# A change to a kernel

A Trainium2 kernel in raw Bass. Each change is traced through the code before it is run; then its result is given, and at the end why.

## The inputs

From the reference program:

~~~python
kernel_name = 'mk_adj_resnorm_d4_adj_r2_585aa7'
~~~

The reference program's inputs, by name, type and shape:

~~~text
x: float32 [128, 128, 128]
adj: float32 [128, 128, 128]
nodemask: float32 [128, 128]
L1_gnn_weight: float32 [5, 128, 128]
L1_gnn_w_ih: float32 [384, 128]
L1_gnn_w_hh: float32 [384, 128]
L1_gnn_b_ih: float32 [384]
L1_gnn_b_hh: float32 [384]
L2_gnn_W: float32 [128, 128]
L2_gnn_b: float32 [128]
L3_gnn_W_rel: float32 [128, 128]
L3_gnn_b_rel: float32 [128]
L3_gnn_W_root: float32 [128, 128]
L3_gnn_ln_gamma: float32 [128]
L3_gnn_ln_beta: float32 [128]
~~~

## The kernel

This version passes the check below. Parts that the changes do not touch are left out, as marked.

~~~python
from contextlib import ExitStack
import concourse.bass as bass
from concourse import mybir
F32 = mybir.dt.float32
F16 = mybir.dt.float16
I32 = mybir.dt.int32
ALU = mybir.AluOpType
ACT = mybir.ActivationFunctionType
AX = mybir.AxisListType
P = 128
C = 4
G = 4
W = C * P
BG = G * C
EPS = 1e-5
TINY_SQ = 1e-30
ATANH_MAX = 1.0 - 1e-7
BALL_MAX = 1.0 - 0.004
SERIES_BELOW = 0.25
SCALE_EXP = 8
PRE_IN, PRE_ART, PRE_XT, PRE_MM, PRE_BALL, PRE_V, PRE_LN, PRE_X1, PRE_X1T = 0, 4, 6, 7, 11, 12, 16, 17, 19
PRE_DINV = 10
POST_V2, POST_LN2, POST_X2, POST_X2T, POST_H, POST_Y = 0, 4, 6, 7, 8, 9
POST_LN3, POST_X3, POST_H3, POST_AGG, POST_CONV, POST_LN4, POST_OUT = 13, 15, 16, 17, 19, 23, 25
ART_STEPS = 22
BALL_STEPS = 5
LN_STEPS = 9
LN3_STEPS = 13
def build(nc, x, adj, nodemask, weight, w_ih, w_hh, b_ih, b_hh, w2, b2, w_rel, b_rel, w_root, gamma, beta, out):
    NB = x.shape[0] // BG
    L = weight.shape[0]
    S = L * G
    SN = S - G
    LOOP0, LOOP1 = 2, NB - 2
    with ExitStack() as ctx:
        def sb(name, shape, dt=F32):
            return ctx.enter_context(nc.sbuf_tensor(name, shape, dt))
        def pb(name, dt=F32):
            return ctx.enter_context(nc.psum_tensor(name, [P, 2048 // mybir.dt.size(dt)], dt))
        def sem(name):
            return ctx.enter_context(nc.semaphore(name))
        def sems(name, n):
            return [sem(f"{name}{i}") for i in range(n)]
        ident = sb("ident", [P, P])
        ident16 = sb("ident16", [P, P], F16)
# ... lines 46 to 54 left out
        down = sb("down", [P, 3])
        bi = sb("bi", [P, 3])
        bh = sb("bh", [P, 3])
        bias_rz = sb("bias_rz", [P, 3])
# ... lines 59 to 94 left out
        n_st = sb("n_st", [P, G, 2, C, P], F16)
        h_st = sb("h_st", [P, G, W])
        hh_st = sb("hh_st", [P, G, W], F16)
        hl_st = sb("hl_st", [P, G, W], F16)
        agg_hi = sb("agg_hi", [P, 2, W], F16)
        agg_lo = sb("agg_lo", [P, 2, W], F16)
        r_s = sb("r_s", [P, 2, W])
        z_s = sb("z_s", [P, 2, W])
        t_s = sb("t_s", [P, 2, W])
        c_s = sb("c_s", [P, 2, W])
        d_s = sb("d_s", [P, 2, W])
# ... lines 106 to 122 left out
        p_hn, p_r, p_in, p_z, p_agg = (pb(f"p_{n}") for n in ("hn", "r", "in", "z", "agg"))
        p_nt = pb("p_nt", F16)
# ... lines 125 to 151 left out
        def ge(eng, s, value):
            if not isinstance(value, int) or value > 0:
                eng.wait_ge(s, value)
        def live(batch):
            return not isinstance(batch, int) or 0 <= batch < NB
        def due(b, t, first, ahead):
            for g in range(G):
                if (first + g) % S == t:
                    batch = b + ahead - (first + g) // S
                    if live(batch):
                        yield batch, g
        def due_batch(b, t, first, ahead):
            batch = b + ahead - first // S
            return [batch] if first % S == t and live(batch) else []
        def earlier(b, t, back):
            batch, slot = (b, t - back) if t >= back else (b - 1, t - back + S)
            return [(batch, slot)] if live(batch) else []
        def following(b, t):
            batch, slot = (b, t + 1) if t < S - 1 else (b + 1, 0)
            return [(batch, slot)] if live(batch) else []
        def run(eng, slot):
            for b in range(-1, LOOP0):
                for t in range(S):
                    slot(b, t)
            with eng.Fori(LOOP0, LOOP1) as b:
                for t in range(S):
                    slot(b, t)
            for b in range(LOOP1, NB + 2):
                for t in range(S):
                    slot(b, t)
        def graphs(row):
            return row[:, :].unsqueeze(1).broadcast_to([P, C, P])
        def columns(small, g):
            return small[:, C * g:C * g + C].unsqueeze(2).broadcast_to([P, C, P])
        def col(small, g, c):
            return small[:, C * g + c:C * g + c + 1]
        RSTD, SHIFT, VAR = 6, 7, 5
        def ln_dve(dve, st, ln, step, steps, batch, st_done):
            me, mo, qe, qo = st[:, :, 1], st[:, :, 4], st[:, :, 2], st[:, :, 5]
            ge(dve, st_done, G * batch + G)
            dve.tensor_tensor(ln[:, 0], me, mo, ALU.add).then_inc(step, 1)
            dve.tensor_tensor(ln[:, 1], me, mo, ALU.subtract).then_inc(step, 1)
            dve.tensor_tensor(ln[:, 2], qe, qo, ALU.add).then_inc(step, 1)
            ge(dve, step, steps * batch + 2)
            dve.tensor_tensor(ln[:, 3], ln[:, 1], ln[:, 1], ALU.mult).then_inc(step, 1)
            ge(dve, step, steps * batch + 4)
            dve.scalar_tensor_tensor(out=ln[:, 4], in0=ln[:, 3], scalar=P / 4.0, in1=ln[:, 2],
                                     op0=ALU.mult, op1=ALU.add).then_inc(step, 1)
            ge(dve, step, steps * batch + 5)
            dve.tensor_scalar(ln[:, VAR], ln[:, 4], 1.0 / P, None, ALU.mult).then_inc(step, 1)
            ge(dve, step, steps * batch + 6)
            dve.tensor_scalar(ln[:, 8], ln[:, VAR], EPS, None, ALU.add).then_inc(step, 1)
        def ln_pool(pool, ln, step, steps, batch, after=7):
            ge(pool, step, steps * batch + after)
            pool.tensor_tensor(ln[:, RSTD], ln[:, 8], half16[:, 1], ALU.pow).then_inc(step, 1)
        def ln_shift(dve, ln, step, steps, batch):
            ge(dve, step, steps * batch + steps - 1)
            dve.scalar_tensor_tensor(out=ln[:, SHIFT], in0=ln[:, 0], scalar=-0.5, in1=ln[:, RSTD],
                                     op0=ALU.mult, op1=ALU.mult).then_inc(step, 1)
        SET_MASK, SET_W2, SET_V = 4, 5, 9
        block = ctx.enter_context(nc.Block())
        @block.sync
        def _(sp):
            def load_x(at, g):
                src = x[bass.ds(at, C), :, :].rearrange("c n d -> n c d")
                sp.dma_start(x_in[:, g], src).then_inc(x_loaded[g], 16)
            def load_adj(at, g):
                src = adj[bass.ds(at, C), :, :].rearrange("c i j -> i c j")
                sp.dma_start(adj_in[:, g], src).then_inc(adj_loaded[g], 16)
# ... lines 221 to 223 left out
            loads = [
                (w_ih_n[:, :, :], w_ih.rearrange("(k p) c -> p k c", p=P)),
                (weight_n[:, :, :], weight.rearrange("l d c -> d l c")),
                (w_hh_n[:, :, :], w_hh.rearrange("(k p) c -> p k c", p=P)),
                (bi[:, :], b_ih.rearrange("(k p) -> p k", p=P)),
                (bh[:, :], b_hh.rearrange("(k p) -> p k", p=P)),
                (mask_n[:, :], nodemask),
# ... lines 231 to 240 left out
            def counts(*values):
                return [v if isinstance(v, int) else sp.compute_val(v) for v in values]
            def slot(b, t):
                for q, g in due(b, t, POST_OUT, -1):
                    at, rows = counts(q * BG + C * g, G * q + g + 1)
                    ge(sp, out_ready, rows)
                    dst = out[bass.ds(at, C), :, :].rearrange("c n d -> n c d")
                    sp.dma_start(dst, v4[:, g]).then_inc(out_stored[g], 16)
                if t == 5 and live(b):
                    at, read = counts(b * BG, G * b)
                    ge(sp, s_set_act, SET_MASK)
                    ge(sp, v2_done, read)
                    sp.dma_start(mask_post[:, :], maskT[:, bass.ds(at, BG)]).then_inc(mask_in, 16)
                    for g in range(G):
                        x1_there, = counts(G * b + g + 1)
                        ge(sp, x1_ready, x1_there)
                        sp.dma_start(x1_post[:, g], x1_pre[:, g]).then_inc(x1_post_in[g], 16)
                if t >= S - G - 1 and t < S - 1 and live(b + 2):
                    g = t - (S - G - 1)
                    at, read = counts((b + 2) * BG + C * g, G * (b + 1) + g + 1)
                    ge(sp, v1_done, read)
                    load_x(at, g)
                if t >= S - G:
                    g = t - (S - G)
                    if live(b + 2):
                        at, read = counts((b + 2) * BG + C * g, G * (b + 1) + g + 1)
                        ge(sp, linked_ready, read)
                        load_adj(at, g)
                    if live(b):
                        read, there = counts(G * (b - 1) + g + 1, 16 * (b + 1))
                        ge(sp, agg3_ps, read)
                        ge(sp, adjT_mid_in[g], there)
                        sp.dma_start(adjT_post[:, g], adjT_mid[:, g]).then_inc(adjT_post_in[g], 16)
                    if live(b + 1):
                        moved, there = counts(16 * (b + 1), G * (b + 1) + g + 1)
                        ge(sp, adjT_post_in[g], moved)
                        ge(sp, adjT_ready, there)
                        sp.dma_start(adjT_mid[:, g], adjT_pre[:, g]).then_inc(adjT_mid_in[g], 16)
# ... lines 279 to 282 left out
        def _(pool):
            pool.memset(ident[:, :], 0.0).then_inc(s_const, 1)
            pool.memset(ident16[:, :], 0.0).then_inc(s_const, 1)
            pool.memset(offdiag[:, :], 1.0).then_inc(s_const, 1)
            pool.memset(half16[:, 0], 0.5).then_inc(s_const, 1)
            pool.memset(half16[:, 1], -0.5).then_inc(s_const, 1)
            pool.wait_ge(s_const, 5)
            for tile, fill in ((ident, 1.0), (ident16, 1.0), (offdiag, 0.0)):
                pool.affine_select(out=tile[:, :], in_=tile[:, :], compare_op=ALU.not_equal, fill=fill, base=0,
                                   pattern=[[-1, P]], channel_multiplier=1).then_inc(s_const, 1)
            pool.wait_ge(s_const, 8)
            def slot(b, t):
                for m, u in earlier(b, t, 1):
                    h_old = h_first if u < G else h_st
                    ge(pool, cand_ready, S * m + u + 1)
                    pool.tensor_tensor(d_s[:, u % 2], h_old[:, u % G], c_s[:, u % 2], ALU.subtract).then_inc(d_ready, 1)
                for q, g in due(b, t, POST_H, -1):
                    ge(pool, dinv_post_done, q + 1)
                    ge(pool, h2b_done, G * q + g + 1)
                    pool.tensor_tensor(h2[:, g % 2], h2[:, g % 2], columns(dinv_post, g), ALU.mult)\
                        .then_inc(h2s_ready, 1)
                for q in due_batch(b, t, POST_LN2 + 1, -1):
                    ln_pool(pool, ln2, ln2_step, LN_STEPS, q)
                for q in due_batch(b, t, POST_LN3 + 1, -1):
                    pool.tensor_tensor(ln3[:, 10], ln3[:, 9], half16[:, 1], ALU.pow).then_inc(ln3_step, 1)
                for q in due_batch(b, t, POST_LN4 + 1, -1):
                    ln_pool(pool, ln4, ln4_step, LN_STEPS, q)
                for p in due_batch(b, t, PRE_LN + 1, 1):
                    ln_pool(pool, ln1, ln1_step, LN_STEPS, p)
                for p in due_batch(b, t, PRE_DINV, 1):
                    ge(pool, degree_done, G * p + G)
                    ge(pool, dinv_mid_done, p)
                    pool.tensor_tensor(dinv_pre[:, :], degree[:, :], half16[:, 1], ALU.pow).then_inc(dinv_pre_done, 1)
                for p, g in due(b, t, PRE_X1 + 1, 1):
                    ge(pool, n_first_hi, G * p + g + 1)
                    pool.tensor_tensor(n_first[:, g, 1], x1_pre[:, g], n_first[:, g, 0], ALU.subtract)\
                        .then_inc(n_first_lo, 1)
                for p, g in due(b, t, PRE_X1T, 1):
                    ge(pool, hh_first_ready, G * p + g + 1)
                    pool.tensor_tensor(hl_first[:, g], h_first[:, g], hh_first[:, g], ALU.subtract)\
                        .then_inc(hl_first_ready, 1)
                for m, u in earlier(b, t, 1):
                    if u < SN:
                        ge(pool, hh_ready, SN * m + u + 1)
                        pool.tensor_tensor(hl_st[:, u % G], h_st[:, u % G], hh_st[:, u % G], ALU.subtract)\
                            .then_inc(hl_ready, 1)
                for p, g in due(b, t, PRE_IN, 1):
                    ge(pool, adj_loaded[g], 16 * (p + 1))
                    ge(pool, degree_done, G * p + g - 1)
                    pool.tensor_tensor(adj_off[:, g % 2], adj_in[:, g], graphs(offdiag), ALU.mult)\
                        .then_inc(adj_off_done, 1)
                for p, g in due(b, t, PRE_XT, 1):
                    ge(pool, art_step, ART_STEPS * (p + 1))
                    ge(pool, sup_ps, G * p + g - 1)
                    pool.tensor_tensor(x_tan[:, g % 2], x_in[:, g], columns(tan_scale, g), ALU.mult)\
                        .then_inc(x_tan_ready, 1)
                for q, g in due(b, t, POST_H3, -1):
                    ge(pool, h3g_done, G * q + g + 1)
                    pool.tensor_tensor(h3[:, g % 2], h3[:, g % 2], graphs(beta_row), ALU.add).then_inc(h3_ready, 1)
                for p in due_batch(b, t, PRE_ART, 1):
                    ge(pool, art_step, ART_STEPS * p + 1)
                    pool.tensor_tensor(art[:, 1], art[:, 0], half16[:, 0], ALU.pow).then_inc(art_step, 1)
                for p in due_batch(b, t, PRE_BALL, 1):
                    ge(pool, ball_step, BALL_STEPS * p + 1)
                    pool.tensor_tensor(ball[:, 1], ball[:, 0], half16[:, 0], ALU.pow).then_inc(ball_step, 1)
                for q in due_batch(b, t, POST_LN3, -1):
                    ln_pool(pool, ln3, ln3_step, LN3_STEPS, q, 10)
            run(pool, slot)
        @block.scalar
        def _(act):
            act.wait_ge(s_set_pe, 1)
            act.activation(w_ihT[:, :, :].rearrange("p k c -> p (k c)"), p_hn[:, 0:3 * P], ACT.Copy).then_inc(s_set_act, 1)
            act.wait_ge(s_set_pe, 2)
            act.activation(weightT[:, 0:W], p_r[:, :], ACT.Copy).then_inc(s_set_act, 1)
            act.wait_ge(s_set_pe, 3)
            act.activation(weightT[:, W:L * P], p_in[:, 0:L * P - W], ACT.Copy).then_inc(s_set_act, 1)
            act.wait_ge(s_set_pe, 4)
            act.activation(maskT[:, :], p_z[:, 0:P], ACT.Copy).then_inc(s_set_act, 1)
            act.wait_ge(s_set_pe, 5)
            act.activation(w2T[:, :], p_z[:, P:2 * P], ACT.Copy).then_inc(s_set_act, 1)
            for k in range(3):
                act.wait_ge(s_set_pe, 6 + k)
                act.activation(vT[:, k, 0:W], (p_hn, p_r, p_in)[k][:, :], ACT.Copy).then_inc(s_set_act, 1)
            act.wait_ge(s_set_pe, 9)
            act.activation(vT[:, :, W:L * P], p_agg[:, 0:3 * P].rearrange("p (k c) -> p k c", k=3), ACT.Copy)\
                .then_inc(s_set_act, 1)
            for l in range(L + 1):
                act.wait_ge(s_set_pe, 10 + l)
                hi = v_hi[:, l] if l < L else u_hi[:, :, :]
                act.activation(hi, (p_a, p_b)[l % 2][:, 0:3 * P].rearrange("p (k c) -> p k c", k=3), ACT.Copy)\
                    .then_inc(s_set_act, 1)
            def apply(dst, src, ln, g, done):
                for c in range(C):
                    last = act.activation(dst[:, g, c], src[:, g, c], ACT.Identity, bias=col(ln[:, SHIFT], g, c),
                                          scale=col(ln[:, RSTD], g, c))
                last.then_inc(done, 1)
            def slot(b, t):
                for m, u in following(b, t):
                    ge(act, agg_ps, S * m + u + 1)
                    act.activation(agg_hi[:, u % 2], p_agg[:, :], ACT.Copy).then_inc(agg_hi_ready, 1)
                for p, g in due(b, t, PRE_X1T, 1):
                    ge(act, x1T_ps, G * p + g + 1)
                    act.activation(h_first[:, g], p_a[:, :], ACT.Copy).then_inc(h_first_ready, 1)
                    act.activation(hh_first[:, g], p_a[:, :], ACT.Copy).then_inc(hh_first_ready, 1)
                for p, g in due(b, t, PRE_MM, 1):
                    ge(act, sup_ps, G * p + g + 1)
                    act.activation(v1[:, g], p_a[:, :].rearrange("p (c d) -> p c d", c=C), ACT.Copy)\
                        .then_inc(sup_ready, 1)
                for p in due_batch(b, t, PRE_BALL + 1, 1):
                    ge(act, ball_step, BALL_STEPS * p + 2)
                    act.activation(ball[:, 2], ball[:, 1], ACT.Tanh).then_inc(ball_step, 1)
                if live(b):
                    ge(act, gates_ps, 4 * (S * b + t) + 2)
                    act.activation(r_s[:, t % 2], p_r[:, :], ACT.Sigmoid, bias=bias_rz[:, 0:1], scale=down[:, 0:1])\
                        .then_inc(r_ready, 1)
                for m, u in earlier(b, t, 1):
                    if u < SN:
                        ge(act, h_done, S * m + u + 1)
                        act.activation(hh_st[:, u % G], h_st[:, u % G], ACT.Copy).then_inc(hh_ready, 1)
                if live(b):
                    ge(act, gates_ps, 4 * (S * b + t) + 4)
                    act.activation(z_s[:, t % 2], p_z[:, :], ACT.Sigmoid, bias=bias_rz[:, 1:2], scale=down[:, 1:2])\
                        .then_inc(z_ready, 1)
                    ge(act, t2_done, S * b + t + 1)
                    act.activation(c_s[:, t % 2], t_s[:, t % 2], ACT.Tanh, bias=bi[:, 2:3], scale=down[:, 2:3])\
                        .then_inc(cand_ready, 1)
                for p in due_batch(b, t, PRE_ART + 1, 1):
                    ge(act, art_step, ART_STEPS * p + 7)
                    act.activation(art[:, 8], art[:, 7], ACT.Ln).then_inc(art_ln_done, 1)
                for q, g in due(b, t, POST_X2, -1):
                    ge(act, ln2_step, LN_STEPS * (q + 1))
                    apply(res, res, ln2, g, x2_ready)
                for q, g in due(b, t, POST_X3, -1):
                    ge(act, ln3_step, LN3_STEPS * (q + 1))
                    apply(res, res, ln3, g, x3_ready)
                for p, g in due(b, t, PRE_X1, 1):
                    ge(act, ln1_step, LN_STEPS * (p + 1))
                    ge(act, x1_post_in[g], 16 * p)
                    apply(x1_pre, v1, ln1, g, x1_ready)
                    ge(act, x1_ready, G * p + g + 1)
                    act.activation(n_first[:, g, 0], x1_pre[:, g], ACT.Copy).then_inc(n_first_hi, 1)
                for p, g in due(b, t, PRE_IN, 1):
                    ge(act, x_loaded[g], 16 * (p + 1))
# ... lines 426 to 438 left out
                for p, g in due(b, t, PRE_IN, 1):
                    ge(act, adjT_ps, G * p + g + 1)
                    ge(act, adjT_mid_in[g], 16 * p)
                    act.activation(adjT_pre[:, g].rearrange("p c i -> p (c i)"), p_a[:, :], ACT.Copy)\
                        .then_inc(adjT_ready, 1)
                for q, g in due(b, t, POST_X2T, -1):
                    ge(act, x2T_ps, G * q + g + 1)
                    ge(act, h2_ps, G * q + g - 1)
                    act.activation(x2T[:, g % 2], p_b[:, :], ACT.Copy).then_inc(x2T_ready, 1)
                for q, g in due(b, t, POST_AGG, -1):
                    ge(act, h3T_ps, G * q + g + 1)
                    ge(act, conv_ps, G * q + g - 1)
                    act.activation(h3T[:, g % 2], p_a[:, :], ACT.Copy).then_inc(h3T_ready, 1)
                    ge(act, agg3_ps, G * q + g + 1)
                    act.activation(agg3[:, g % 2], p_b[:, :], ACT.Copy).then_inc(agg3_ready, 1)
            run(act, slot)
        @block.vector
        def _(dve):
# ... lines 457 to 466 left out
            dve.wait_ge(s_set_dve, 4)
            down_i, up_i = down[:, :].bitcast(I32), up[:, :].bitcast(I32)
            dve.tensor_scalar(down_i, up_i, 0x7F800000, None, ALU.bitwise_and).then_inc(s_set_dve, 1)
            dve.wait_ge(s_set_dve, 5)
            dve.tensor_scalar(up_i, down_i, -1.0, float((254 + SCALE_EXP) << 23), ALU.mult, ALU.add).then_inc(s_set_dve, 1)
            dve.wait_ge(s_set_dve, 6)
            dve.tensor_scalar(down_i, up_i, -1.0, float(254 << 23), ALU.mult, ALU.add).then_inc(s_set_dve, 1)
            for k in range(3):
                dve.tensor_scalar(vT[:, k], vT[:, k], up[:, k:k + 1], None, ALU.mult).then_inc(s_set_dve, 1)
                dve.tensor_scalar(w_hh_n[:, k], w_hh_n[:, k], up[:, k:k + 1], None, ALU.mult).then_inc(s_set_dve, 1)
            dve.wait_ge(s_w[3], 16)
            dve.wait_ge(s_w[4], 16)
            dve.tensor_tensor(bias_rz[:, :], bi[:, :], bh[:, :], ALU.add).then_inc(s_set_dve, 1)
            dve.tensor_tensor(bias_hn[:, :], bh[:, 2:3], up[:, 2:3], ALU.mult).then_inc(s_set_dve, 1)
            for l in range(L + 1):
                dve.wait_ge(s_set_act, 10 + l)
                hi, lo = (v_hi[:, l], v_lo[:, l]) if l < L else (u_hi[:, :, :], u_lo[:, :, :])
                dve.tensor_tensor(lo, (p_a, p_b)[l % 2][:, 0:3 * P].rearrange("p (k c) -> p k c", k=3), hi, ALU.subtract)\
                    .then_inc(s_set_dve, 1)
            def bn(src, g, st, done, src_done, value):
                ge(dve, src_done, value)
                for c in range(C):
                    last = dve.bn_stats(st[:, C * g + c], src[:, g, c])
                last.then_inc(done, 1)
            def art_steps(p):
                k0 = ART_STEPS * p
                def ts(dst, src, wait, a, c_, oa, ob=ALU.bypass):
                    ge(dve, art_step, k0 + wait)
                    dve.tensor_scalar(dst, src, a, c_, oa, ob).then_inc(art_step, 1)
                def tt(dst, i0, i1, wait, op):
                    ge(dve, art_step, k0 + wait)
                    dve.tensor_tensor(dst, i0, i1, op).then_inc(art_step, 1)
                return k0, ts, tt
            def slot(b, t):
                n = S * b + t
                for m, u in earlier(b, t, 1):
                    ge(dve, z_ready, S * m + u + 1)
                    ge(dve, d_ready, S * m + u + 1)
                    dve.tensor_tensor(d_s[:, u % 2], z_s[:, u % 2], d_s[:, u % 2], ALU.mult).then_inc(zd_done, 1)
                    ge(dve, zd_done, S * m + u + 1)
                    if u < G:
                        ge(dve, hT_ps, G * (m - 1) + u + 1)
                    dve.tensor_tensor(h_st[:, u % G], c_s[:, u % 2], d_s[:, u % 2], ALU.add).then_inc(h_done, 1)
                for m, u in following(b, t):
                    ge(dve, agg_hi_ready, S * m + u + 1)
                    dve.tensor_tensor(agg_lo[:, u % 2], p_agg[:, :], agg_hi[:, u % 2], ALU.subtract)\
                        .then_inc(agg_lo_ready, 1)
                for q, g in due(b, t, POST_H, -1):
                    ge(dve, h2_ps, G * q + g + 1)
                    ge(dve, y_ps, G * q + g - 1)
                    dve.tensor_tensor(h2[:, g % 2], p_b[:, :].rearrange("p (c d) -> p c d", c=C), graphs(b2_row), ALU.add)\
                        .then_inc(h2b_done, 1)
                for q, g in due(b, t, POST_CONV, -1):
                    ge(dve, conv_ps, G * q + g + 1)
                    ge(dve, out_stored[g], 16 * q)
                    dve.tensor_tensor(v4[:, g], p_b[:, :].rearrange("p (c d) -> p c d", c=C), graphs(b_rel_row),
                                      ALU.add).then_inc(conv_done, 1)
                for p in due_batch(b, t, PRE_ART + 2, 1):
                    k0, ts, tt = art_steps(p)
                    ge(dve, art_ln_done, p + 1)
                    ge(dve, art_step, k0 + 18)
                    dve.scalar_tensor_tensor(out=art[:, 9], in0=art[:, 8], scalar=0.5, in1=art[:, 6],
                                             op0=ALU.mult, op1=ALU.mult).then_inc(art_step, 1)
                    tt(art[:, 11], art[:, 5], art[:, 9], 19, ALU.subtract)
                    tt(art[:, 11], art[:, 11], art[:, 10], 20, ALU.mult)
                    tt(tan_scale[:, :], art[:, 11], art[:, 9], 21, ALU.add)
                if live(b):
                    ge(dve, r_ready, n + 1)
                    dve.scalar_tensor_tensor(out=t_s[:, t % 2], in0=p_hn[:, :], scalar=bias_hn[:, 0:1],
                                             in1=r_s[:, t % 2], op0=ALU.add, op1=ALU.mult).then_inc(t_done, 1)
                    if 2 <= t < SN + 2:
                        u = t - 2
                        ge(dve, nt_ps, SN * b + u + 1)
                        dve.tensor_copy(n_st[:, u % G].rearrange("p s c d -> p (s c d)"), p_nt[:, :]).then_inc(n_ready, 1)
                    ge(dve, gates_ps, 4 * n + 3)
                    ge(dve, t_done, n + 1)
                    dve.tensor_tensor(t_s[:, t % 2], p_in[:, :], t_s[:, t % 2], ALU.add).then_inc(t2_done, 1)
                for q in due_batch(b, t, POST_LN2 + 1, -1):
                    ln_shift(dve, ln2, ln2_step, LN_STEPS, q)
                for q in due_batch(b, t, POST_LN4 + 1, -1):
                    ln_shift(dve, ln4, ln4_step, LN_STEPS, q)
                for p in due_batch(b, t, PRE_LN + 1, 1):
                    ln_shift(dve, ln1, ln1_step, LN_STEPS, p)
                for q in due_batch(b, t, POST_LN3 + 1, -1):
                    ln_shift(dve, ln3, ln3_step, LN3_STEPS, q)
                for p in due_batch(b, t, PRE_ART + 1, 1):
                    k0, ts, tt = art_steps(p)
                    ts(art[:, 2], art[:, 1], 2, ATANH_MAX, None, ALU.min)
                    ts(art[:, 3], art[:, 2], 3, 1.0, None, ALU.add)
                    ts(art[:, 4], art[:, 2], 4, -1.0, 1.0, ALU.mult, ALU.add)
                    ge(dve, art_step, k0 + 5)
                    dve.reciprocal(art[:, 5], art[:, 4]).then_inc(art_step, 1)
                    tt(art[:, 7], art[:, 3], art[:, 5], 6, ALU.mult)
                    ge(dve, art_step, k0 + 7)
                    dve.reciprocal(art[:, 6], art[:, 1]).then_inc(art_step, 1)
                    tt(art[:, 3], art[:, 2], art[:, 2], 8, ALU.mult)
                    ts(art[:, 4], art[:, 3], 9, 1.0 / 15, None, ALU.mult)
                    for i, k in enumerate((13, 11, 9, 7, 5, 3)):
                        ge(dve, art_step, k0 + 10 + i)
                        dve.scalar_tensor_tensor(out=art[:, 4], in0=art[:, 4], scalar=1.0 / k, in1=art[:, 3],
                                                 op0=ALU.add, op1=ALU.mult).then_inc(art_step, 1)
                    ts(art[:, 5], art[:, 4], 16, 1.0, None, ALU.add)
                    ts(art[:, 10], art[:, 2], 17, SERIES_BELOW, None, ALU.is_lt)
                for p in due_batch(b, t, PRE_BALL + 1, 1):
# ... lines 571 to 574 left out
                    dve.scalar_tensor_tensor(out=ball[:, 3], in0=ball[:, 2], scalar=BALL_MAX, in1=ball[:, 3],
                                             op0=ALU.min, op1=ALU.mult).then_inc(ball_step, 1)
                for p, g in due(b, t, PRE_V, 1):
                    ge(dve, ball_step, BALL_STEPS * (p + 1))
                    for c in range(C):
                        last = dve.scalar_tensor_tensor(out=v1[:, g, c], in0=v1[:, g, c], scalar=col(ball[:, 3], g, c),
                                                        in1=x_in[:, g, c], op0=ALU.mult, op1=ALU.add)
                    last.then_inc(v1_done, 1)
                    bn(v1, g, st1, st1_done, v1_done, G * p + g + 1)
                for q, g in due(b, t, POST_H3, -1):
                    ge(dve, x3_ready, G * q + g + 1)
                    ge(dve, agg3_ps, G * q + g - 1)
                    for c in range(C):
                        last = dve.scalar_tensor_tensor(out=h3[:, g % 2, c], in0=res[:, g, c], scalar=col(ln3[:, 10], g, c),
                                                        in1=gamma_row[:, :], op0=ALU.mult, op1=ALU.mult)
                    last.then_inc(h3g_done, 1)
                for q, g in due(b, t, POST_OUT, -1):
                    ge(dve, ln4_step, LN_STEPS * (q + 1))
                    for c in range(C):
                        last = dve.tensor_scalar(v4[:, g, c], v4[:, g, c], col(ln4[:, RSTD], g, c),
                                                 col(ln4[:, SHIFT], g, c), ALU.mult, ALU.add)
                    last.then_inc(out_ready, 1)
                if t == PRE_ART - 1:
                    if live(b - 1):
                        ge(dve, dinv_mid_done, b)
                        ge(dve, v3_done, G * (b - 1))
                        dve.tensor_copy(dinv_post[:, :], dinv_mid[:, :])\
                            .then_inc(dinv_post_done, 1)
                    if live(b):
                        ge(dve, dinv_pre_done, b + 1)
                        ge(dve, dinv_post_done, b)
# ... lines 606 to 613 left out
                for q in due_batch(b, t, POST_LN3, -1):
# ... lines 615 to 618 left out
                    ge(dve, ln3_step, k0 + 8)
                    dve.tensor_tensor(ln3[:, 9], ln3[:, 9], ln3[:, VAR], ALU.mult).then_inc(ln3_step, 1)
                    ge(dve, ln3_step, k0 + 9)
                    dve.tensor_scalar(ln3[:, 9], ln3[:, 9], EPS, None, ALU.add).then_inc(ln3_step, 1)
                for p in due_batch(b, t, PRE_ART, 1):
                    ge(dve, sumsq_done, G * p + G)
# ... lines 625 to 640 left out
                for q, g in due(b, t, POST_CONV, -1):
                    ge(dve, relu_ready, G * q + g + 1)
                    dve.scalar_tensor_tensor(out=v4[:, g], in0=res[:, g], scalar=2.0, in1=v4[:, g],
                                             op0=ALU.mult, op1=ALU.add).then_inc(v4_done, 1)
                    bn(v4, g, st4, st4_done, v4_done, G * q + g + 1)
                for q, g in due(b, t, POST_Y, -1):
# ... lines 647 to 665 left out
        def _(pe):
            def turn(dst, src, n, identity=ident):
                for k in range(n):
                    last = pe.transpose(dst[:, P * k:P * k + P], src(k), identity[:, :])
                return last
            pe.wait_ge(s_const, 8)
            pe.wait_ge(s_w[0], 16)
            turn(p_hn, lambda k: w_ih_n[:, k], 3).then_inc(s_set_pe, 1)
            pe.wait_ge(s_w[1], 16)
            turn(p_r, lambda k: weight_n[:, k], C).then_inc(s_set_pe, 1)
            turn(p_in, lambda k: weight_n[:, C + k], L - C).then_inc(s_set_pe, 1)
            pe.wait_ge(s_w[5], 16)
            turn(p_z, lambda k: mask_n[:, :], 1).then_inc(s_set_pe, 1)
            pe.wait_ge(s_w[6], 16)
            pe.wait_ge(s_set_act, SET_MASK)
            turn(p_z[:, P:2 * P], lambda k: w2_n[:, :], 1).then_inc(s_set_pe, 1)
            pe.wait_ge(s_set_act, SET_W2)
            for k in range(3):
                pe.matmul((p_hn, p_r, p_in)[k][:, :], w_ihT[:, k], weightT[:, 0:W], start=True, stop=True)\
                    .then_inc(s_set_pe, 1)
            for k in range(3):
                last = pe.matmul(p_agg[:, P * k:P * k + P], w_ihT[:, k], weightT[:, W:L * P], start=True, stop=True)
            last.then_inc(s_set_pe, 1)
            pe.wait_ge(s_set_dve, 13)
            for l in range(L + 1):
                if l >= 2:
                    pe.wait_ge(s_set_dve, 15 + l - 1)
                src = (lambda k: vT[:, k, P * l:P * l + P]) if l < L else (lambda k: w_hh_n[:, k])
                turn((p_a, p_b)[l % 2], src, 3).then_inc(s_set_pe, 1)
            pe.wait_ge(s_set_dve, 15 + L + 1)
            for k in range(8, 13):
# ... lines 697 to 699 left out
            def claim(b, bank):
                if reader[bank]:
                    s, per, off, c = reader[bank]
                    ge(pe, s, per * (b + off) + c)
            def read_by(b, bank, s, batch_off, g):
                reader[bank] = (s, G, batch_off, g + 1)
            def next_iteration():
                for k, v in reader.items():
                    if v:
                        reader[k] = (v[0], v[1], v[2] - 1, v[3])
            def split3(bank, hi, lo, xh, xl, start, stop, before_lo=None):
                pe.matmul(bank[:, :], hi, xh, start=start, stop=False)
                pe.matmul(bank[:, :], lo, xh, start=False, stop=False)
                if before_lo:
                    before_lo()
                return pe.matmul(bank[:, :], hi, xl, start=False, stop=stop)
            def off_of(first, g, ahead):
                return ahead - (first + g) // S
            def aggregate(b, t):
                g = t % G
                n_old = n_first if t < G else n_st
                if t < G:
                    ge(pe, n_first_lo, G * b + g + 1)
                    ge(pe, linked_ready, G * b + g + 1)
                else:
                    ge(pe, n_ready, SN * b + t - G + 1)
                ge(pe, agg_lo_ready, S * b + t)
                for c in range(C):
                    for part in range(2):
                        last = pe.matmul(p_agg[:, P * c:P * c + P], n_old[:, g, part, c], linked[:, g, P * c:P * c + P],
                                         start=(part == 0), stop=(part == 1))
                last.then_inc(agg_ps, 1)
            def slot(b, t):
                g0, l, n = t % G, t // G, S * b + t
                for m, u in following(b, t):
                    aggregate(m, u)
                for p, g in due(b, t, PRE_MM, 1):
                    ge(pe, x_tan_ready, G * p + g + 1)
                    claim(b, "a")
                    for c in range(C):
                        last = pe.matmul(p_a[:, P * c:P * c + P], adjT_pre[:, g, c], x_tan[:, g % 2, c],
                                         start=True, stop=True)
                    last.then_inc(sup_ps, 1)
                    read_by(b, "a", sup_ready, off_of(PRE_MM, g, 1), g)
                for p, g in due(b, t, PRE_X1T, 1):
                    ge(pe, x1_ready, G * p + g + 1)
                    claim(b, "a")
                    turn(p_a, lambda c: x1_pre[:, g, c], C).then_inc(x1T_ps, 1)
                    read_by(b, "a", hh_first_ready, off_of(PRE_X1T, g, 1), g)
                for q, g in due(b, t, POST_CONV, -1):
# ... lines 750 to 754 left out
                        pe.matmul(o, agg3[:, g % 2, P * c:P * c + P], w_rel_s[:, :], start=True, stop=False)
                        last = pe.matmul(o, h3T[:, g % 2, P * c:P * c + P], w_root_s[:, :], start=False, stop=True)
                    last.then_inc(conv_ps, 1)
                    read_by(b, "b", conv_done, off_of(POST_CONV, g, -1), g)
                for q, g in due(b, t, POST_H, -1):
                    ge(pe, x2T_ready, G * q + g + 1)
                    claim(b, "b")
                    for c in range(C):
                        last = pe.matmul(p_b[:, P * c:P * c + P], x2T[:, g % 2, P * c:P * c + P], w2T[:, :],
                                         start=True, stop=True)
                    last.then_inc(h2_ps, 1)
                    read_by(b, "b", h2b_done, off_of(POST_H, g, -1), g)
                if live(b) and 2 <= t < SN + 2:
                    u = t - 2
                    ge(pe, hl_ready, SN * b + u + 1)
                    ge(pe, n_ready, SN * b + u)
                    turn(p_nt, lambda c: hh_st[:, u % G, P * c:P * c + P], C, ident16)
                    turn(p_nt[:, W:2 * W], lambda c: hl_st[:, u % G, P * c:P * c + P], C, ident16).then_inc(nt_ps, 1)
                if live(b):
                    if l == 0:
                        ge(pe, hl_first_ready, G * b + g0 + 1)
                        hh, hl = hh_first[:, g0], hl_first[:, g0]
                    else:
                        ge(pe, hl_ready, SN * b + t - G + 1)
                        hh, hl = hh_st[:, g0], hl_st[:, g0]
                    ah, al = agg_hi[:, t % 2], agg_lo[:, t % 2]
                    ge(pe, t_done, n)
                    split3(p_hn, u_hi[:, 2], u_lo[:, 2], hh, hl, True, True).then_inc(gates_ps, 1)
                    ge(pe, r_ready, n)
                    split3(p_r, u_hi[:, 0], u_lo[:, 0], hh, hl, True, False)
                    ge(pe, agg_hi_ready, n + 1)
                    split3(p_r, v_hi[:, l, 0], v_lo[:, l, 0], ah, al, False, True,
                           lambda: ge(pe, agg_lo_ready, n + 1)).then_inc(gates_ps, 1)
                    ge(pe, t2_done, n)
                    split3(p_in, v_hi[:, l, 2], v_lo[:, l, 2], ah, al, True, True).then_inc(gates_ps, 1)
                    ge(pe, z_ready, n)
                    split3(p_z, u_hi[:, 1], u_lo[:, 1], hh, hl, True, False)
                    split3(p_z, v_hi[:, l, 1], v_lo[:, l, 1], ah, al, False, True).then_inc(gates_ps, 1)
                for p, g in due(b, t, PRE_IN, 1):
                    ge(pe, adj_loaded[g], 16 * (p + 1))
                    claim(b, "a")
                    turn(p_a, lambda c: adj_in[:, g, c], C).then_inc(adjT_ps, 1)
                    read_by(b, "a", adjT_ready, off_of(PRE_IN, g, 1), g)
                for q, g in due(b, t, POST_V2, -1):
                    ge(pe, h_done, S * q + S - G + g + 1)
                    claim(b, "b")
                    turn(p_b, lambda c: h_st[:, g, P * c:P * c + P], C).then_inc(hT_ps, 1)
                    read_by(b, "b", v2_done, off_of(POST_V2, g, -1), g)
                for q, g in due(b, t, POST_X2T, -1):
                    ge(pe, x2_ready, G * q + g + 1)
                    claim(b, "b")
                    turn(p_b, lambda c: res[:, g, c], C).then_inc(x2T_ps, 1)
                    read_by(b, "b", x2T_ready, off_of(POST_X2T, g, -1), g)
                for q, g in due(b, t, POST_Y, -1):
# ... lines 809 to 816 left out
                for q, g in due(b, t, POST_AGG, -1):
                    ge(pe, h3_ready, G * q + g + 1)
                    claim(b, "a")
                    turn(p_a, lambda c: h3[:, g % 2, c], C).then_inc(h3T_ps, 1)
                    read_by(b, "a", h3T_ready, off_of(POST_AGG, g, -1), g)
                    claim(b, "b")
# ... lines 823 to 830 left out
_INS = ['x', 'adj', 'nodemask', 'L1_gnn_weight', 'L1_gnn_w_ih', 'L1_gnn_w_hh', 'L1_gnn_b_ih', 'L1_gnn_b_hh',
        'L2_gnn_W', 'L2_gnn_b', 'L3_gnn_W_rel', 'L3_gnn_b_rel', 'L3_gnn_W_root', 'L3_gnn_ln_gamma', 'L3_gnn_ln_beta']
_OUTS = [((128, 128, 128), 'float32')]
def kernel(**inputs):
# ... lines 835 to 840 left out
    for name in _INS:
        a = _np.ascontiguousarray(inputs[name])
        arrays[f"in_{name}_dram"] = a
        args.append(nc.dram_tensor(f"in_{name}_dram", a.shape, _mybir.dt.from_np(a.dtype), kind="ExternalInput").ap())
    for i, (shape, dtype) in enumerate(_OUTS):
        dt = _mybir.dt.from_np(_np.dtype(dtype))
        args.append(nc.dram_tensor(f"out_{i}_dram", shape, dt, kind="ExternalOutput").ap())
# ... lines 848 to 852 left out
~~~

## The check

Each version is built for the chip and then run in the instruction-level simulator with its race detector on. The run must end, and the outputs must be finite and agree with the reference within bounds. A version can fail by a data race, a semaphore race, a deadlock, NaN or inf, wrong values, a read of memory that it has not written, or a refusal by the build. The simulator fills memory that was never written with NaN and refuses most reads of bytes that still belong to an earlier tile. The race detector takes semaphore waits and drains, with what follows from them, as order. Queue order serves between TensorE's matmuls and transposes, except in the row-tile case below; on another engine it does not order a compute instruction's write after an earlier compute instruction's read, whatever the distance. It also counts as data races, when nothing orders them, two engines on one PSUM bank and 32-partition quadrant, reads included; two matmuls from different row tiles of one tiling mode into one bank and quadrant; and two Pool instructions in which different Q7 cores both read or both write the same 16 partitions, the cores being counted from each operand's start partition. A wait on an engine's compute instruction covers its earlier compute instructions. Most reads of SBUF or PSUM bytes last written under another tensor's name are refused, padding included.

## Change 1, to the kernel above

~~~diff
--- before.py
+++ after.py
@@ -292,6 +292,11 @@
                                    pattern=[[-1, P]], channel_multiplier=1).then_inc(s_const, 1)
             pool.wait_ge(s_const, 8)
             def slot(b, t):
+                for m, u in earlier(b, t, 2):
+                    if u < SN:
+                        ge(pool, hh_ready, SN * m + u + 1)
+                        pool.tensor_tensor(hl_st[:, u % G], h_st[:, u % G], hh_st[:, u % G], ALU.subtract)\
+                            .then_inc(hl_ready, 1)
                 for m, u in earlier(b, t, 1):
                     h_old = h_first if u < G else h_st
                     ge(pool, cand_ready, S * m + u + 1)
@@ -321,11 +326,6 @@
                     ge(pool, hh_first_ready, G * p + g + 1)
                     pool.tensor_tensor(hl_first[:, g], h_first[:, g], hh_first[:, g], ALU.subtract)\
                         .then_inc(hl_first_ready, 1)
-                for m, u in earlier(b, t, 1):
-                    if u < SN:
-                        ge(pool, hh_ready, SN * m + u + 1)
-                        pool.tensor_tensor(hl_st[:, u % G], h_st[:, u % G], hh_st[:, u % G], ALU.subtract)\
-                            .then_inc(hl_ready, 1)
                 for p, g in due(b, t, PRE_IN, 1):
                     ge(pool, adj_loaded[g], 16 * (p + 1))
                     ge(pool, degree_done, G * p + g - 1)
@@ -377,9 +377,6 @@
                                           scale=col(ln[:, RSTD], g, c))
                 last.then_inc(done, 1)
             def slot(b, t):
-                for m, u in following(b, t):
-                    ge(act, agg_ps, S * m + u + 1)
-                    act.activation(agg_hi[:, u % 2], p_agg[:, :], ACT.Copy).then_inc(agg_hi_ready, 1)
                 for p, g in due(b, t, PRE_X1T, 1):
                     ge(act, x1T_ps, G * p + g + 1)
                     act.activation(h_first[:, g], p_a[:, :], ACT.Copy).then_inc(h_first_ready, 1)
@@ -395,17 +392,22 @@
                     ge(act, gates_ps, 4 * (S * b + t) + 2)
                     act.activation(r_s[:, t % 2], p_r[:, :], ACT.Sigmoid, bias=bias_rz[:, 0:1], scale=down[:, 0:1])\
                         .then_inc(r_ready, 1)
+                for m, u in following(b, t):
+                    ge(act, agg_ps, S * m + u + 1)
+                    act.activation(agg_hi[:, u % 2], p_agg[:, :], ACT.Copy).then_inc(agg_hi_ready, 1)
+                if live(b):
+                    ge(act, gates_ps, 4 * (S * b + t) + 4)
+                    ge(act, zd_done, S * b + t - 1)
+                    act.activation(z_s[:, t % 2], p_z[:, :], ACT.Sigmoid, bias=bias_rz[:, 1:2], scale=down[:, 1:2])\
+                        .then_inc(z_ready, 1)
+                    ge(act, t2_done, S * b + t + 1)
+                    ge(act, h_done, S * b + t - 1)
+                    act.activation(c_s[:, t % 2], t_s[:, t % 2], ACT.Tanh, bias=bi[:, 2:3], scale=down[:, 2:3])\
+                        .then_inc(cand_ready, 1)
                 for m, u in earlier(b, t, 1):
                     if u < SN:
                         ge(act, h_done, S * m + u + 1)
                         act.activation(hh_st[:, u % G], h_st[:, u % G], ACT.Copy).then_inc(hh_ready, 1)
-                if live(b):
-                    ge(act, gates_ps, 4 * (S * b + t) + 4)
-                    act.activation(z_s[:, t % 2], p_z[:, :], ACT.Sigmoid, bias=bias_rz[:, 1:2], scale=down[:, 1:2])\
-                        .then_inc(z_ready, 1)
-                    ge(act, t2_done, S * b + t + 1)
-                    act.activation(c_s[:, t % 2], t_s[:, t % 2], ACT.Tanh, bias=bi[:, 2:3], scale=down[:, 2:3])\
-                        .then_inc(cand_ready, 1)
                 for p in due_batch(b, t, PRE_ART + 1, 1):
                     ge(act, art_step, ART_STEPS * p + 7)
                     act.activation(art[:, 8], art[:, 7], ACT.Ln).then_inc(art_ln_done, 1)
@@ -499,18 +501,6 @@
                 return k0, ts, tt
             def slot(b, t):
                 n = S * b + t
-                for m, u in earlier(b, t, 1):
-                    ge(dve, z_ready, S * m + u + 1)
-                    ge(dve, d_ready, S * m + u + 1)
-                    dve.tensor_tensor(d_s[:, u % 2], z_s[:, u % 2], d_s[:, u % 2], ALU.mult).then_inc(zd_done, 1)
-                    ge(dve, zd_done, S * m + u + 1)
-                    if u < G:
-                        ge(dve, hT_ps, G * (m - 1) + u + 1)
-                    dve.tensor_tensor(h_st[:, u % G], c_s[:, u % 2], d_s[:, u % 2], ALU.add).then_inc(h_done, 1)
-                for m, u in following(b, t):
-                    ge(dve, agg_hi_ready, S * m + u + 1)
-                    dve.tensor_tensor(agg_lo[:, u % 2], p_agg[:, :], agg_hi[:, u % 2], ALU.subtract)\
-                        .then_inc(agg_lo_ready, 1)
                 for q, g in due(b, t, POST_H, -1):
                     ge(dve, h2_ps, G * q + g + 1)
                     ge(dve, y_ps, G * q + g - 1)
@@ -534,13 +524,26 @@
                     ge(dve, r_ready, n + 1)
                     dve.scalar_tensor_tensor(out=t_s[:, t % 2], in0=p_hn[:, :], scalar=bias_hn[:, 0:1],
                                              in1=r_s[:, t % 2], op0=ALU.add, op1=ALU.mult).then_inc(t_done, 1)
-                    if 2 <= t < SN + 2:
-                        u = t - 2
-                        ge(dve, nt_ps, SN * b + u + 1)
-                        dve.tensor_copy(n_st[:, u % G].rearrange("p s c d -> p (s c d)"), p_nt[:, :]).then_inc(n_ready, 1)
+                for m, u in following(b, t):
+                    ge(dve, agg_hi_ready, S * m + u + 1)
+                    dve.tensor_tensor(agg_lo[:, u % 2], p_agg[:, :], agg_hi[:, u % 2], ALU.subtract)\
+                        .then_inc(agg_lo_ready, 1)
+                if live(b):
                     ge(dve, gates_ps, 4 * n + 3)
                     ge(dve, t_done, n + 1)
                     dve.tensor_tensor(t_s[:, t % 2], p_in[:, :], t_s[:, t % 2], ALU.add).then_inc(t2_done, 1)
+                for m, u in earlier(b, t, 1):
+                    ge(dve, z_ready, S * m + u + 1)
+                    ge(dve, d_ready, S * m + u + 1)
+                    dve.tensor_tensor(d_s[:, u % 2], z_s[:, u % 2], d_s[:, u % 2], ALU.mult).then_inc(zd_done, 1)
+                    ge(dve, zd_done, S * m + u + 1)
+                    if u < G:
+                        ge(dve, hT_ps, G * (m - 1) + u + 1)
+                    dve.tensor_tensor(h_st[:, u % G], c_s[:, u % 2], d_s[:, u % 2], ALU.add).then_inc(h_done, 1)
+                if live(b) and 2 <= t < SN + 2:
+                    u = t - 2
+                    ge(dve, nt_ps, SN * b + u + 1)
+                    dve.tensor_copy(n_st[:, u % G].rearrange("p s c d -> p (s c d)"), p_nt[:, :]).then_inc(n_ready, 1)
                 for q in due_batch(b, t, POST_LN2 + 1, -1):
                     ln_shift(dve, ln2, ln2_step, LN_STEPS, q)
                 for q in due_batch(b, t, POST_LN4 + 1, -1):
@@ -731,8 +734,6 @@
                 last.then_inc(agg_ps, 1)
             def slot(b, t):
                 g0, l, n = t % G, t // G, S * b + t
-                for m, u in following(b, t):
-                    aggregate(m, u)
                 for p, g in due(b, t, PRE_MM, 1):
                     ge(pe, x_tan_ready, G * p + g + 1)
                     claim(b, "a")
@@ -764,12 +765,6 @@
                                          start=True, stop=True)
                     last.then_inc(h2_ps, 1)
                     read_by(b, "b", h2b_done, off_of(POST_H, g, -1), g)
-                if live(b) and 2 <= t < SN + 2:
-                    u = t - 2
-                    ge(pe, hl_ready, SN * b + u + 1)
-                    ge(pe, n_ready, SN * b + u)
-                    turn(p_nt, lambda c: hh_st[:, u % G, P * c:P * c + P], C, ident16)
-                    turn(p_nt[:, W:2 * W], lambda c: hl_st[:, u % G, P * c:P * c + P], C, ident16).then_inc(nt_ps, 1)
                 if live(b):
                     if l == 0:
                         ge(pe, hl_first_ready, G * b + g0 + 1)
@@ -785,11 +780,20 @@
                     ge(pe, agg_hi_ready, n + 1)
                     split3(p_r, v_hi[:, l, 0], v_lo[:, l, 0], ah, al, False, True,
                            lambda: ge(pe, agg_lo_ready, n + 1)).then_inc(gates_ps, 1)
+                for m, u in following(b, t):
+                    aggregate(m, u)
+                if live(b):
                     ge(pe, t2_done, n)
                     split3(p_in, v_hi[:, l, 2], v_lo[:, l, 2], ah, al, True, True).then_inc(gates_ps, 1)
                     ge(pe, z_ready, n)
                     split3(p_z, u_hi[:, 1], u_lo[:, 1], hh, hl, True, False)
                     split3(p_z, v_hi[:, l, 1], v_lo[:, l, 1], ah, al, False, True).then_inc(gates_ps, 1)
+                if live(b) and 2 <= t < SN + 2:
+                    u = t - 2
+                    ge(pe, hl_ready, SN * b + u + 1)
+                    ge(pe, n_ready, SN * b + u)
+                    turn(p_nt, lambda c: hh_st[:, u % G, P * c:P * c + P], C, ident16)
+                    turn(p_nt[:, W:2 * W], lambda c: hl_st[:, u % G, P * c:P * c + P], C, ident16).then_inc(nt_ps, 1)
                 for p, g in due(b, t, PRE_IN, 1):
                     ge(pe, adj_loaded[g], 16 * (p + 1))
                     claim(b, "a")
~~~

### Trace

1. The hunks in order.
- Pool: the `hl_st` subtract moves from late in the slot (`earlier(b, t, 1)`) to its head (`earlier(b, t, 2)`). Touches `hl_st`, `h_st`, `hh_st`, `hh_ready`, `hl_ready`.
- ACT: `agg_hi` moves from the head to after the r sigmoid. z gains `ge(act, zd_done, S * b + t - 1)`, tanh gains `ge(act, h_done, S * b + t - 1)`, and the `hh_st` copy moves after tanh.
- DVE: `zd`/`h` moves from the head to after `t2`, `agg_lo` to between `t_done` and `t2`, and the `n_st` copy to after `h`.
- PE: `aggregate(m, u)` moves from the head to after the p_r gates, and the `p_nt` transposes to after the p_z gates.

2. Constants. The vT copy of `W:L*P` from `p_agg[:, 0:3 * P]` split in three gives L=5, so S=20 and SN=16. With x of 128 rows, NB=8 and the register loop covers b=2..5. Write n = 20b+t.

3. Pool `hl`. For u=0..15 it runs at t=2..17. At t=0 and 1, `earlier(b, t, 2)` gives u=18 and 19, which `u < SN` drops. So 16 increments per batch remain and `SN * m + u + 1` matches. The first consumer is the PE nt at slot t with u=t-2, waiting `hl_ready` SN*b+t-1, which Pool supplies at the head of the same slot. The gates at slot t need u=t-4, which is older. Counts close.

4. Can the slots deadlock? Take a middle slot t=8 of batch 0, n=8.
- PE: gates wait `t_done` 8 and `r_ready` 8 (slot 7), `agg_hi_ready` 9 and `agg_lo_ready` 9 (agg 8, made in slot 7 by `following`). Then aggregate(9) waits `agg_lo_ready` 9 and `n_ready` 6, that is n of u=5, copied in DVE slot 7. p_in waits `t2_done` 8, p_z waits `z_ready` 8. The nt of u=6 waits `hl_ready` 7.
- ACT: r waits `gates_ps` 34; `agg_hi`(9) waits `agg_ps` 10, next on PE; z waits `gates_ps` 36 and `zd_done` 7 (u=6, DVE slot 7); c waits `t2_done` 9 and `h_done` 7; hh(7) waits `h_done` 8.
- DVE: t waits `r_ready` 9; `agg_lo`(9) waits `agg_hi_ready` 10; `t2` waits `gates_ps` 35; zd(7) waits `z_ready` 8 and `d_ready` 8; then h(7), then the nt copy with `nt_ps` 7.
- Pool: hl(6) waits `hh_ready` 7 from ACT slot 7; d(7) waits `cand_ready` 8, also ACT slot 7.
Each edge points to the previous slot or to an earlier place in this one: r, agg, agg_hi, agg_lo, t2, zd/h, hh. No cycle here.

5. First trips. At (-1,19) `live(b)` is false, yet aggregate(0,0) sits outside the guard and runs. It needs `n_first_lo` 1 from Pool slot (-1,18). g=1 is made at (-1,19) for slot (0,0), g=2 at (0,0) for slot (0,1), and g=3 at (0,1) for slot (0,2). At (0,0), ACT's new waits are -1 and are skipped; at (0,1) they are 0. `hl_first` for g=0 comes at (-1,19), before gate slot (0,0). Last trips: `following(7,19)` is not live, and h(19) of batch 7 runs at (8,0) through `earlier`. Both ends close.

6. Batch boundary. h(0) of batch m in DVE slot (m,1) waits `hT_ps` 4(m-1)+1. That transpose is at the end of PE slot (m,0) and needs `h_done` 20(m-1)+17, long past. Its `claim(b, "b")` waits on an earlier p_b reader: for the same-slot POST_CONV that is `conv_done`, near the top of DVE slot (m,0). h(19) of batch m-1 in DVE slot (m,0) needs d(19) from the same Pool slot. No loop.

7. Does moving `hh` behind z and c leave `c_s`, `z_s` or `d_s` unordered? c(n) overwrites the buffer of n-2, read by Pool d(n-2) and DVE h(n-2). `h_done` at n-1 means h of n-2 is done, and h waited on `d_ready`. z(n) overwrites z of n-2; `zd_done` n-1 covers zd(n-2). d(u) writes `d_s` after `cand_ready` u+1, and c(u) waited `h_done` u-1, so h(u-2) is done. All three closed by the two added waits.

8. `t_s` and `r_s`. t(n) overwrites `t_s` of n-2, last read by c(n-2). `r_ready` n+1 is a later ACT instruction, so it covers c(n-2), which itself waited for `t2`. r(n) waits `gates_ps` 4n+2, behind PE's `ge(pe, t_done, n)`. Closed.

9. `h_st[:, u % G]`, written by h(u), was read by hl(u-4), hh(u-4) and d(u). Pool ran hl(u-4) in slot u-2, before d(u) in slot u+1, and `d_ready` u+1 covers earlier Pool work. hh(u-4) precedes z(u) on ACT, covered by `z_ready`. d(u)'s read of h(u-4) is ordered by c(u)'s `h_done` wait. Closed.

10. `hh_st` and `hl_st`. hh(u) at ACT slot u+1 follows z(u+1), whose `gates_ps` 4(n+1)+4 wait covers every matmul of PE slot u and the older nt(u-4). Pool's read in hl(u-4) is covered because PE slot u waited on that `hl_ready` (for u<4, slots 16..19 of the previous batch did). hl(u) waits `hh_ready`, so it follows the same PE reads. Does nt(u) read before hh(u+4)? nt is at PE slot u+2, hh(u+4) at ACT slot u+5 behind gates. Closed.

11. Aggregation buffers and bank. PE rewrites `p_agg` after `agg_lo_ready` n+1; `agg_lo` waited on `agg_hi`, so both readers are finished and never overlap each other. `agg_hi`(t+1) overwrites that of t-1, read by PE slot t-1 and by `agg_lo`(t-1); `agg_ps` orders both. `agg_lo`(t+1) inherits this through `agg_hi_ready`. p_r gates already had `agg_lo_ready` n+1 before aggregate. Separate banks keep the accumulation groups apart.

12. `p_nt` and `n_st`. Each nt waits `n_ready` SN*b+u, so the previous copy is out. The copy into `n_st[:, u % G]` waits `nt_ps`; aggregate(u), the last reader of u-4, was issued in PE slot u-1. The PSUM page of the Trainium skill says matmuls complete in program order, so that increment covers it.

13. Waits lost by blocks now ahead of the moved ones. DVE POST_H has `y_ps`, POST_CONV `out_stored`, and the art tail `art_step`. ACT's `h_first` write follows `x1T_ps`, and old d reads were covered by c's `h_done` waits many slots before. PE's x1T, PRE_MM and POST_H keep their own waits and claims. The writer of `linked` is left out; it is not on Pool, and `agg_lo` and `agg_hi` stay ahead of the left-out DVE and ACT lines, so the printed order does not weaken.

14. Weighing: operands and semaphore ownership are unchanged, all Pool operands start at partition 0, and no cycle or open hazard was found. The riskiest access is the tanh write to `c_s`, closed by `ge(act, h_done, S * b + t - 1)`. The forecast is a pass, with the left-out lines as residual risk.

Verdict before the run: it passes the check (chance of passing: 90 in 100).

### Result

The version passed the check.

## Why change 1 passed

A near version failed with a data race:

~~~text
RaceCondition: Single-core race (core 0)
WRITE(z_s) without proper synchronization with prior op READ(z_s) which is DVE instruction #273, but this WRITE is only synchronized with DVE instructions through #272.
Prior Instruction I-4088 : DVE TensorTensor wait:S[d_ready]>=18 out=[dt.float32@d_s_set+512:[[1024, 128], [1, 512]]] in=[dt.float32@z_s_set+512:[[1024, 128], [1, 512]], dt.float32@d_s_set+512:[[1024, 128], [1, 512]]] op=AluOpType.mult  update:S[zd_done]++1
[cut]
~~~

From that version to this one:

~~~diff
--- before.py
+++ after.py
@@ -398,7 +398,9 @@
                 if live(b):
                     ge(act, gates_ps, 4 * (S * b + t) + 4)
+                    ge(act, zd_done, S * b + t - 1)
                     act.activation(z_s[:, t % 2], p_z[:, :], ACT.Sigmoid, bias=bias_rz[:, 1:2], scale=down[:, 1:2])\
                         .then_inc(z_ready, 1)
                     ge(act, t2_done, S * b + t + 1)
+                    ge(act, h_done, S * b + t - 1)
                     act.activation(c_s[:, t % 2], t_s[:, t % 2], ACT.Tanh, bias=bi[:, 2:3], scale=down[:, 2:3])\
                         .then_inc(cand_ready, 1)
~~~

The easiest break is the sigmoid's overwrite of `z_s[:, t % 2]` while DVE may still be reading it. The diff moved the `zd_done` multiply from before `t2` to after it in the slot. In the original kernel, `ge(pe, t2_done, n)` ahead of p_in therefore covered zd(n-2), and z(n) inherited that through its `gates_ps` wait. Now t2(n-1) precedes zd(n-2).

The near version lacks `ge(act, zd_done, S * b + t - 1)`. Its message names the multiply with `S[d_ready]>=18`, so u=17 of batch 0; the write is likely z(19). PE slot 19 reaches only t2(18), likely #272, and the next DVE instruction is #273. Earlier slots stay ordered by accident. hh(u) waits for h(u) while `u < SN`, and in slot 18 aggregate(19) waits `n_ready` 16, whose copy follows zd(16). In slot 19 the next aggregate belongs to batch 1 and reads `n_first`, so both covers are gone. With the line, z(19) waits `zd_done` 18, which is zd(17).

The added `h_done` wait is redundant for `c_s`: `t2_done` n+1 means t2(n), issued after h(n-2). The deciding rule is the check's: on DVE a wait covers that instruction and earlier ones, not the next.

On a chip. No chip run of this version is shown, and a pass in the simulator leaves that open.

The trace in hindsight. The forecast was right. Step 7 decided it: "`zd_done` n-1 covers zd(n-2)" is the order that the near version lacked. Step 14 is false in "The riskiest access is the tanh write to `c_s`, closed by `ge(act, h_done, S * b + t - 1)`". The riskiest is the `z_s` write; `c_s` is already closed by `ge(act, t2_done, S * b + t + 1)`, since t2(n) follows h(n-2) on DVE and d(n-2) was awaited there. The counts in steps 2 to 6 and 8 to 12 hold on recount. Step 13's remark on `linked` rested on left-out lines; the pass settles that doubt for the checker, as it does the deadlock question of steps 4 to 6.

To carry over. When a read is moved later on its engine in a double-buffered pipeline, recheck which semaphore count still covers it before the buffer's next write, especially in the last slots of a batch where guarded waits drop out.
